# AdaLN block: selective-scan mixer and top-1 routed feed-forward over eight batches

A Trainium2 kernel in raw Bass, and a series of changes to it. Each change is traced through the code, then its result is given.

A front section computes the modulation, layer statistics, projections and convolution of all eight batches, keeping `xs_all` and `zs_all` in SBUF. Then `run_steps` runs ten steps of eight slots `k`; step i prepares batch i + 1, scans batch i, mixes batch j = i - 1, runs expert tiles 2 to 11 of batch f = i - 2 and, in slot 7, tiles 0 and 1 of batch j. The tensor engine fills PSUM banks 0 to 3 for the scan, 4 and 5 for hidden tiles and the mask, 6 for `net_out` and 7 for the shared `misc`. The scalar engine makes decays, ReLU tiles in `g_ring` and normalised tokens, the vector engine scans and takes statistics, and the pool engine adds and subtracts. Each engine has its own instruction stream, and only counting semaphores, compared with per-batch totals, order one engine against another.

## The kernel

This version passes the check below.

~~~python
from contextlib import ExitStack
import numpy as np
import concourse.bass as bass
from concourse import mybir
FP32 = mybir.dt.float32
FP32R = mybir.dt.float32r
BF16 = mybir.dt.bfloat16
ALU = mybir.AluOpType
ACT = mybir.ActivationFunctionType
AX = mybir.AxisListType.X
BATCH, T, D = 8, 512, 128
STATES, RANK, HIDDEN, EXPERTS = 16, 64, 512, 2
NETS = EXPERTS + 1
CHUNKS = T // 128
HCH = HIDDEN // 128
TILES = NETS * HCH
PER_UNIT = 2
UNITS = STATES // PER_UNIT
ADDS = UNITS - 1
HALF = 32
LN_EPS, DT_EPS, GATE_FLOOR = 1e-5, 1e-5, 0.25
RING = 4
G_RING = 3
COLS = {}
_at = 0
for _name, _n in (("conv", 3), ("b_dt", 1), ("a_log", STATES), ("d", 1), ("b1", TILES), ("b2", NETS),
                  ("c", BATCH), ("gate", EXPERTS)):
    COLS[_name] = (_at, _at + _n)
    _at += _n
N_COLS = _at
SLOT_TILES = [[2], [3, 4], [5], [6, 7], [8, 9], [10], [11], [0, 1]]
MASK_AFTER = SLOT_TILES[0][-1]
assert MASK_AFTER < HCH - 1 and sorted(sum(SLOT_TILES, [])) == list(range(TILES))
MISC_ORDER = [("c", -1), ("o", -1), ("dt", 1), ("x2t", -1), ("b", 1), ("xn2t", -1), ("gate", -1)]
def adaln_kernel(nc, x, xT, cols, wsq, wmod, wlow, w1, w2, sel, ident, outT):
    ctx = ExitStack()
    with ctx:
        def sb(name, shape, dt=FP32):
            return ctx.enter_context(nc.sbuf_tensor(name, shape, dt))
        def sem(name):
            return ctx.enter_context(nc.semaphore(name))
        cols_sb = sb("cols_sb", [128, N_COLS])
        wsq_sb = sb("wsq_sb", [128, 4 * D])
        wmod_sb = sb("wmod_sb", [128, 6 * D])
        wlow_sb = sb("wlow_sb", [RANK, 4 * D])
        w1_sb = sb("w1_sb", [128, NETS, HIDDEN])
        w2_sb = sb("w2_sb", [128, NETS, HCH, D])
        sel_in = sb("sel_in", [128, STATES])
        ident_sb = sb("ident_sb", [128, 128])
        ident_bf = sb("ident_bf", [128, 128], BF16)
        sel_sb = sb("sel_sb", [128, STATES, 128], FP32R)
        m_dt = sb("m_dt", [128, D])
        m_c = sb("m_c", [128, D])
        a_pos = sb("a_pos", [128, STATES])
        a_neg = sb("a_neg", [128, STATES])
        b2_sum = sb("b2_sum", [128, 1])
        b2_gb = sb("b2_gb", [128, BATCH])
        c_silu = sb("c_silu", [128, BATCH])
        mod = sb("mod", [128, 6, BATCH])
        g_sign = sb("g_sign", [128, 2, BATCH])
        g_size = sb("g_size", [128, 2, BATCH])
        ones_col = sb("ones_col", [128, 1])
        half_neg = sb("half_neg", [128, BATCH * CHUNKS])
        eps_row = sb("eps_row", [128, CHUNKS])
        def col(name, i=0, n=1):
            return cols_sb[:, COLS[name][0] + i:COLS[name][0] + i + n]
        w_xc, w_z = wsq_sb[:, 0:D], wsq_sb[:, D:2 * D]
        w_out = wsq_sb[:, 2 * D:3 * D]
        w_b = wsq_sb[:, 3 * D:4 * D]
        x_res = sb("x_res", [128, BATCH * T])
        xs_all = sb("xs_all", [128, BATCH * T])
        zs_all = sb("zs_all", [128, BATCH * T])
        dt_two = sb("dt_two", [128, 2, T])
        u_two = sb("u_two", [128, 2, T])
        b_two = sb("b_two", [128, 2, T], FP32R)
        x_tok = sb("x_tok", [128, BATCH, CHUNKS, D])
        a_stats = sb("a_stats", [128, BATCH * CHUNKS, 6])
        a_mean = sb("a_mean", [128, BATCH * CHUNKS])
        a_diff = sb("a_diff", [128, BATCH * CHUNKS])
        a_var = sb("a_var", [128, BATCH * CHUNKS])
        a_rstd = sb("a_rstd", [128, BATCH * CHUNKS])
        x_norm = sb("x_norm", [128, 2, CHUNKS, D])
        h1 = sb("h1", [128, 2, T])
        conv = sb("conv", [128, 2, T])
        y_sb, attn = h1[:, 0], h1[:, 1]
        x2_norm, x2_tok = x_norm[:, 0], x_tok[:, 0]
        a_ring = sb("a_ring", [128, RING, PER_UNIT, T])
        s_ring = sb("s_ring", [128, RING, PER_UNIT, T])
        s_acc = sb("s_acc", [128, PER_UNIT, T])
        s_sum = sb("s_sum", [128, T])
        dt_abs = sb("dt_abs", [128, T])
        dt_log = sb("dt_log", [128, T])
        dt_pos = sb("dt_pos", [128, T])
        x2_two = sb("x2_two", [128, 2, CHUNKS, 128])
        b_stats = sb("b_stats", [128, CHUNKS, 6])
        b_mv = sb("b_mv", [128, CHUNKS, 2])
        b_var = sb("b_var", [128, CHUNKS])
        b_rstd = sb("b_rstd", [128, CHUNKS])
        mean_two = sb("mean_two", [128, CHUNKS])
        neg_mean = sb("neg_mean", [128, CHUNKS])
        b_shift = sb("b_shift", [128, CHUNKS])
        h2 = sb("h2", [128, NETS, T])
        g_max = sb("g_max", [128, CHUNKS])
        g_sub = sb("g_sub", [128, CHUNKS, EXPERTS])
        g_exp = sb("g_exp", [128, CHUNKS, EXPERTS])
        g_den = sb("g_den", [128, CHUNKS])
        g_inv = sb("g_inv", [128, CHUNKS])
        g_prob = sb("g_prob", [128, CHUNKS, EXPERTS])
        g_first = sb("g_first", [128, CHUNKS], BF16)
        g_ring = sb("g_ring", [128, G_RING, T])
        net_sb = sb("net_sb", [128, T])
        out_sb = sb("out_sb", [128, T])
        bank = ctx.enter_context(nc.psum_tensor("bank", [128, 8, 512], FP32))
        misc = bank[:, 7, :]
        net_out = bank[:, 6, :]
        ld_cols, ld_wsq, ld_wmod, ld_wlow = sem("ld_cols"), sem("ld_wsq"), sem("ld_wmod"), sem("ld_wlow")
        ld_w1, ld_w2, ld_sel, ld_ident, ld_xT = sem("ld_w1"), sem("ld_w2"), sem("ld_sel"), sem("ld_ident"), sem("ld_xT")
        ld_x = [sem("ld_x_0"), sem("ld_x_1"), sem("ld_x_2_3"), sem("ld_x_4_5"), sem("ld_x_6_7")]
        consts_set, sel_done, ident_done, cond_done = sem("consts_set"), sem("sel_done"), sem("ident_done"), sem("cond_done")
        mod_mm, low_mm, mod_done, low_done = sem("mod_mm"), sem("low_mm"), sem("mod_done"), sem("low_done")
        a_exp_done, a_done, mod_step = sem("a_exp_done"), sem("a_done"), sem("mod_step")
        a_stats_done, a_sum_done = sem("a_stats_done"), sem("a_sum_done")
        a_rstd_done = sem("a_rstd_done")
        a_norm_done, a_norm_pool = sem("a_norm_done"), sem("a_norm_pool")
        a_xt_done, a_h_done = sem("a_xt_done"), sem("a_h_done")
        xc_mm, z_mm, conv_mid, conv_done = sem("xc_mm"), sem("z_mm"), sem("conv_mid"), sem("conv_done")
        zs_done, xs_done = sem("zs_done"), sem("xs_done")
        b_mm, b_hi, b_lo, dt_mm = sem("b_mm"), sem("b_hi"), sem("b_lo"), sem("dt_mm")
        dt_act, dt_relu, dt_done, u_done = sem("dt_act"), sem("dt_relu"), sem("dt_done"), sem("u_done")
        b_cast, decay_done, bu_done, scan_done = sem("b_cast"), sem("decay_done"), sem("bu_done"), sem("scan_done")
        units_added, sum_done = sem("units_added"), sem("sum_done")
        c_mm, cs_done, y_done, o_mm, attn_done, x2_done = (sem("c_mm"), sem("cs_done"), sem("y_done"), sem("o_mm"),
                                                           sem("attn_done"), sem("x2_done"))
        x2t_mm, b_stats_done, b_mv_done = sem("x2t_mm"), sem("b_stats_done"), sem("b_mv_done")
        x2_tok_done = sem("x2_tok_done")
        b_var_done, b_rstd_done, b_norm_done = sem("b_var_done"), sem("b_rstd_done"), sem("b_norm_done")
        xn2t_mm, h2_done = sem("xn2t_mm"), sem("h2_done")
        gate_mm, gate_dve, gate_exp = sem("gate_mm"), sem("gate_dve"), sem("gate_exp")
        mask_mm, first_done, second_done = sem("mask_mm"), sem("first_done"), sem("second_done")
        net_scaled = sem("net_scaled")
        hid_mm, hid_done, net_mm = sem("hid_mm"), sem("hid_done"), sem("net_mm")
        out_done, stored = sem("out_done"), sem("stored")
        MISC_FREED = {"b": (b_lo, 1, 1), "gate": (gate_dve, 6, 2), "c": (cs_done, 1, 1), "o": (attn_done, 1, 1),
                      "dt": (dt_act, 3, 1), "x2t": (x2_tok_done, 1, 1),
                      "xn2t": (h2_done, 1, 1)}
        def seq(tile, b):
            return tile[:, bass.ds(b * T, T)]
        def settled(eng):
            eng.wait_ge(consts_set, 4)
        def hidden_bank(parity, t):
            return bank[:, 4 + (parity + t + (t > MASK_AFTER)) % 2]
        def mask_bank(parity):
            return bank[:, 4 + (parity + MASK_AFTER + 1) % 2]
        def units_released(i, k):
            k -= RING
            if k < 0:
                i, k = i - 1, k + UNITS
            return ADDS * i + max(k, 1)
        def stages(i):
            if not isinstance(i, int):
                return dict.fromkeys(("prepare", "scan", "mix", "experts"), True)
            return {n: 0 <= i + o < BATCH for n, o in
                    (("prepare", 1), ("scan", 0), ("mix", -1), ("experts", -2))}
        FIRST_LOOPED, END_LOOPED = 3, BATCH - 1
        GROUPS = [(0, 1), (1, 2), (2, 4), (4, 6), (6, 8)]
        assert GROUPS[-1][1] == BATCH
        def run_steps(eng, step):
            for i in range(FIRST_LOOPED):
                step(i, i % 2)
            with eng.Fori(0, (END_LOOPED - FIRST_LOOPED) // 2) as q:
                for half in range(2):
                    step(FIRST_LOOPED + half + 2 * q, (FIRST_LOOPED + half) % 2)
            for i in range(END_LOOPED, BATCH + 2):
                step(i, i % 2)
        block = ctx.enter_context(nc.Block())
        @block.sync
        def _(sp):
            x_v = x.rearrange("b (c p) d -> p b c d", p=128)
            for (first, end), loaded in zip(GROUPS, ld_x):
                sp.dma_start(x_tok[:, first:end], x_v[:, first:end]).then_inc(loaded, 16)
                if first == 0:
                    sp.dma_start(ident_sb[:], ident).then_inc(ld_ident, 16)
                    sp.dma_start(wsq_sb[:], wsq).then_inc(ld_wsq, 16)
            sp.dma_start(wlow_sb[:], wlow).then_inc(ld_wlow, 16)
            sp.dma_start(x_res[:], xT).then_inc(ld_xT, 16)
            sp.dma_start(w1_sb[:], w1).then_inc(ld_w1, 16)
            sp.dma_start(w2_sb[:], w2).then_inc(ld_w2, 16)
            with sp.Fori(0, BATCH) as b:
                sp.wait_ge(out_done, b + 1)
                sp.dma_start(outT[:, bass.ds(b * T, T)], out_sb[:]).then_inc(stored, 16)
            sp.wait_ge(stored, 16 * BATCH)
        @block.tensor
        def _(pe):
            pe.wait_ge(ld_wmod, 16)
            pe.wait_ge(cond_done, 1)
            for m in range(6):
                last = nc.tensor.matmul(bank[:, 2, m * BATCH:(m + 1) * BATCH], wmod_sb[:, m * D:(m + 1) * D], c_silu[:],
                                        start=True, stop=True)
            last.then_inc(mod_mm, 1)
            def transposes(b, par, normalised, count):
                pe.wait_ge(normalised, count)
                if not isinstance(b, int) or b >= 2:
                    pe.wait_ge(a_h_done, b - 1)
                for c in range(CHUNKS):
                    last = nc.tensor.transpose(bank[:, 4 + par, c * 128:(c + 1) * 128], x_norm[:, par, c], ident_sb[:])
                last.then_inc(a_xt_done, 1)
            def project(b, par):
                pe.wait_ge(a_h_done, b + 1)
                if not isinstance(b, int) or b >= 2:
                    pe.wait_ge(conv_done, 2 * b - 2)
                nc.tensor.matmul(bank[:, 6 + par], w_xc, h1[:, par], start=True, stop=True).then_inc(xc_mm, 1)
                if not isinstance(b, int) or b >= 2:
                    pe.wait_ge(zs_done, b - 1)
                nc.tensor.matmul(bank[:, par], w_z, h1[:, par], start=True, stop=True).then_inc(z_mm, 1)
            pe.wait_ge(ld_ident, 16)
            transposes(0, 0, a_norm_done, CHUNKS)
            pe.wait_ge(ld_wlow, 16)
            nc.tensor.matmul(bank[:, 3, 0:D], wlow_sb[:, 0:D], wlow_sb[:, D:2 * D], start=True, stop=True)
            nc.tensor.matmul(bank[:, 3, D:2 * D], wlow_sb[:, 2 * D:3 * D], wlow_sb[:, 3 * D:4 * D],
                             start=True, stop=True).then_inc(low_mm, 1)
            pe.wait_ge(ld_wsq, 16)
            transposes(1, 1, a_norm_done, 2 * CHUNKS)
            project(0, 0)
            def pair(q):
                b = 2 * q + 1
                transposes(b + 1, 0, a_norm_done, CHUNKS * (q + 3))
                project(b, 1)
                transposes(b + 2, 1, a_norm_pool, 2 * (q + 1))
                project(b + 1, 0)
            with pe.Fori(0, BATCH // 2 - 2) as q:
                pair(q)
            pe.wait_ge(mod_done, 1)
            pe.wait_ge(low_done, 2)
            pe.wait_ge(xs_done, 1)
            nc.tensor.matmul(bank[:, 2], w_b, seq(xs_all, 0), start=True, stop=True).then_inc(b_mm, 1)
            nc.tensor.matmul(bank[:, 3], m_dt[:], seq(xs_all, 0), start=True, stop=True).then_inc(dt_mm, 1)
            pair(BATCH // 2 - 2)
            project(BATCH - 1, 1)
            pe.wait_ge(zs_done, BATCH)
            pe.wait_ge(dt_relu, 1)
            pe.wait_ge(dt_act, 1)
            pe.wait_ge(sel_done, 1)
            pe.wait_ge(ident_done, 1)
            pe.wait_ge(ld_w1, 16)
            pe.wait_ge(ld_w2, 16)
            def misc_free(user, i):
                names = [n for n, _ in MISC_ORDER]
                at = names.index(user)
                if isinstance(i, int):
                    for n, (name, o) in enumerate(MISC_ORDER):
                        done = min(max(i + o + (n < at), 0), BATCH)
                        if done and name != user:
                            s, per, read = MISC_FREED[name]
                            pe.wait_ge(s, per * (done - 1) + read)
                else:
                    name, o = MISC_ORDER[at - 1]
                    s, per, read = MISC_FREED[name]
                    pe.wait_ge(s, per * (i + o - (at == 0)) + read)
            def step(i, par):
                on = stages(i)
                p, j, f = i + 1, i - 1, i - 2
                def hidden(b, parity, t):
                    if t == 0:
                        pe.wait_ge(h2_done, b + 1)
                    if t == min(HCH, MASK_AFTER + 2):
                        pe.wait_ge(first_done, b + 1)
                    if t == 2 * HCH:
                        pe.wait_ge(second_done, b + 1)
                    n = TILES * b + t - (t != MASK_AFTER + 1)
                    if not isinstance(b, int) or n > 0:
                        pe.wait_ge(hid_done, n)
                    e, m = divmod(t, HCH)
                    nc.tensor.matmul(hidden_bank(parity, t), w1_sb[:, e, m * 128:(m + 1) * 128], h2[:, e],
                                     start=True, stop=True).then_inc(hid_mm, 1)
                def output(b, t):
                    e, m = divmod(t, HCH)
                    if t == 0 and (not isinstance(b, int) or b > 0):
                        pe.wait_ge(net_scaled, b)
                    pe.wait_ge(hid_done, TILES * b + t + 1)
                    nc.tensor.matmul(net_out, w2_sb[:, e, m], g_ring[:, t % G_RING],
                                     start=(t == 0), stop=(t == TILES - 1)).then_inc(net_mm, 1)
                def experts_tiles(b, parity, k):
                    for t in SLOT_TILES[k]:
                        hidden(b, parity, t)
                        if t:
                            output(b, t - 1)
                    if t == TILES - 1:
                        output(b, t)
                for k in range(UNITS):
                    if on["scan"]:
                        if k == 0:
                            pe.wait_ge(b_lo, i + 1)
                        n = UNITS * i + k - 1
                        if not isinstance(i, int) or n > 0:
                            pe.wait_ge(scan_done, n)
                        for s in range(PER_UNIT):
                            last = nc.tensor.matmul(bank[:, PER_UNIT * (k % 2) + s], sel_sb[:, PER_UNIT * k + s],
                                                    b_two[:, par], start=True, stop=True)
                        last.then_inc(b_cast, 1)
                    if k == 1 and on["mix"]:
                        misc_free("c", i)
                        nc.tensor.matmul(misc, m_c[:], seq(xs_all, j), start=True, stop=True).then_inc(c_mm, 1)
                    if k == 2 and on["mix"]:
                        misc_free("o", i)
                        pe.wait_ge(y_done, j + 1)
                        nc.tensor.matmul(misc, w_out, y_sb, start=True, stop=True).then_inc(o_mm, 1)
                    if k == 3 and on["prepare"]:
                        if isinstance(i, int) and i == 0:
                            pe.wait_ge(conv_done, 2 * BATCH)
                            pe.wait_ge(xs_done, BATCH)
                        misc_free("dt", i)
                        nc.tensor.matmul(misc, m_dt[:], seq(xs_all, p), start=True, stop=True).then_inc(dt_mm, 1)
                    if k == 4 and on["mix"]:
                        misc_free("x2t", i)
                        pe.wait_ge(x2_done, j + 1)
                        for c in range(CHUNKS):
                            last = nc.tensor.transpose(misc[:, c * 128:(c + 1) * 128], x2_two[:, 1 - par, c], ident_sb[:])
                        last.then_inc(x2t_mm, 1)
                    if k == 5 and on["prepare"]:
                        misc_free("b", i)
                        nc.tensor.matmul(misc, w_b, seq(xs_all, p), start=True, stop=True).then_inc(b_mm, 1)
                    if k == 6 and on["mix"]:
                        misc_free("xn2t", i)
                        pe.wait_ge(b_norm_done, CHUNKS * j + CHUNKS)
                        for c in range(CHUNKS):
                            last = nc.tensor.transpose(misc[:, c * 128:(c + 1) * 128], x2_norm[:, c], ident_sb[:])
                        last.then_inc(xn2t_mm, 1)
                    if k == 7 and on["mix"]:
                        misc_free("gate", i)
                        for c in range(CHUNKS):
                            last = nc.tensor.matmul(misc[:, EXPERTS * c:EXPERTS * (c + 1)], h2[:, 0, c * 128:(c + 1) * 128],
                                                    col("gate", 0, EXPERTS), start=True, stop=True)
                        last.then_inc(gate_mm, 1)
                    if k < UNITS - 1 and on["experts"]:
                        experts_tiles(f, par, k)
                    if k == 0 and on["experts"]:
                        pe.wait_ge(hid_done, TILES * f + MASK_AFTER)
                        pe.wait_ge(gate_dve, 6 * f + 6)
                        mask = mask_bank(par)
                        for c in range(CHUNKS):
                            last = nc.tensor.matmul(mask[:, c * 128:(c + 1) * 128],
                                                    g_first[:, c:c + 1].to_broadcast([128, 128]), ident_bf[:],
                                                    start=True, stop=True)
                        last.then_inc(mask_mm, 1)
                    if k == UNITS - 1 and on["mix"]:
                        experts_tiles(j, 1 - par, k)
            run_steps(pe, step)
        @block.scalar
        def _(act):
            act.dma_start(cols_sb[:], cols).then_inc(ld_cols, 16)
            act.dma_start(wmod_sb[:], wmod).then_inc(ld_wmod, 16)
            act.dma_start(sel_in[:], sel).then_inc(ld_sel, 16)
            act.wait_ge(ld_cols, 16)
            nc.scalar.activation(c_silu[:], col("c", 0, BATCH), ACT.Silu).then_inc(cond_done, 1)
            act.wait_ge(ld_sel, 16)
            nc.scalar.activation(sel_sb[:], sel_in[:].unsqueeze(2).to_broadcast([128, STATES, 128]), ACT.Copy).then_inc(sel_done, 1)
            def modulate(b, par):
                act.wait_ge(a_xt_done, b + 1)
                if not isinstance(b, int) or b >= 2:
                    act.wait_ge(z_mm, b - 1)
                settled(act)
                nc.scalar.activation(h1[:, par], bank[:, 4 + par], ACT.Identity, bias=mod[:, 0, bass.ds(b, 1)],
                                     scale=mod[:, 1, bass.ds(b, 1)]).then_inc(a_h_done, 1)
            def middle_tap_and_z(b, par):
                act.wait_ge(xc_mm, b + 1)
                if not isinstance(b, int) or b >= 2:
                    act.wait_ge(xs_done, b - 1)
                nc.scalar.activation(conv[:, par], bank[:, 6 + par], ACT.Copy, scale=col("conv", 1)).then_inc(conv_mid, 1)
                act.wait_ge(z_mm, b + 1)
                settled(act)
                nc.scalar.activation(seq(zs_all, b), bank[:, par], ACT.Silu).then_inc(zs_done, 1)
            def silu_conv(b, par):
                act.wait_ge(conv_done, 2 * b + 2)
                settled(act)
                nc.scalar.activation(seq(xs_all, b), conv[:, par], ACT.Silu).then_inc(xs_done, 1)
            def split_b(p, par, projected):
                act.wait_ge(b_mm, p + 1)
                nc.scalar.activation(b_two[:, par], projected, ACT.Copy).then_inc(b_hi, 1)
            def dt_parts(p, projected):
                act.wait_ge(dt_mm, p + 1)
                if not isinstance(p, int) or p > 0:
                    act.wait_ge(dt_done, p)
                nc.scalar.activation(dt_pos[:], projected, ACT.Relu, bias=col("b_dt")).then_inc(dt_relu, 1)
                nc.scalar.activation(dt_abs[:], projected, ACT.Abs, bias=col("b_dt")).then_inc(dt_act, 1)
            def dt_logarithm(p):
                act.wait_ge(dt_act, 3 * p + 1)
                nc.scalar.activation(dt_abs[:], dt_abs[:], ACT.Exp, scale=-1.0).then_inc(dt_act, 1)
                act.wait_ge(dt_act, 3 * p + 2)
                nc.scalar.activation(dt_log[:], dt_abs[:], ACT.Ln, bias=ones_col[:]).then_inc(dt_act, 1)
            def decays(i, k, par):
                if k == 0:
                    act.wait_ge(dt_done, i + 1)
                n = UNITS * i + k - RING + 1
                if not isinstance(i, int) or n > 0:
                    act.wait_ge(scan_done, n)
                for s in range(PER_UNIT):
                    n = PER_UNIT * k + s
                    last = nc.scalar.activation(a_ring[:, k % RING, s, 1:T], dt_two[:, par, 1:T], ACT.Exp,
                                                scale=a_neg[:, n:n + 1])
                last.then_inc(decay_done, 1)
            act.wait_ge(mod_done, 1)
            modulate(0, 0)
            modulate(1, 1)
            middle_tap_and_z(0, 0)
            def pair(q):
                b = 2 * q + 1
                modulate(b + 1, 0)
                middle_tap_and_z(b, 1)
                silu_conv(b - 1, 0)
                modulate(b + 2, 1)
                middle_tap_and_z(b + 1, 0)
                silu_conv(b, 1)
            with act.Fori(0, BATCH // 2 - 2) as q:
                pair(q)
            split_b(0, 0, bank[:, 2])
            pair(BATCH // 2 - 2)
            middle_tap_and_z(BATCH - 1, 1)
            silu_conv(BATCH - 2, 0)
            dt_parts(0, bank[:, 3])
            silu_conv(BATCH - 1, 1)
            nc.scalar.preload_act_table_set("natural_log_exp_and_others")
            dt_logarithm(0)
            nc.scalar.activation(a_pos[:], col("a_log", 0, STATES), ACT.Exp).then_inc(a_exp_done, 1)
            act.wait_ge(a_exp_done, 1)
            nc.scalar.activation(a_neg[:], a_pos[:], ACT.Copy, scale=-1.0).then_inc(a_done, 1)
            act.wait_ge(a_done, 1)
            act.wait_ge(consts_set, 4)
            decays(0, 0, 0)
            def step(i, par):
                on = stages(i)
                p, j, f = i + 1, i - 1, i - 2
                for k in range(UNITS):
                    if k == 7 and on["experts"]:
                        act.wait_ge(net_mm, TILES * f + TILES)
                        if not isinstance(f, int) or f > 0:
                            act.wait_ge(out_done, f)
                        settled(act)
                        nc.scalar.activation(net_sb[:], net_out, ACT.Identity, bias=b2_gb[:, bass.ds(f, 1)],
                                             scale=mod[:, 5, bass.ds(f, 1)]).then_inc(net_scaled, 1)
                    if k == 3 and on["prepare"]:
                        dt_parts(p, misc)
                    if k == 4 and on["mix"]:
                        act.wait_ge(x2t_mm, j + 1)
                        if not isinstance(j, int) or j > 0:
                            act.wait_ge(b_norm_done, CHUNKS * j)
                        nc.scalar.activation(x2_tok.rearrange("p c d -> p (c d)"), misc, ACT.Copy).then_inc(x2_tok_done, 1)
                    if k == 5 and on["prepare"]:
                        split_b(p, 1 - par, misc)
                    if k == 6 and on["mix"]:
                        act.wait_ge(xn2t_mm, j + 1)
                        if not isinstance(j, int) or j > 0:
                            act.wait_ge(second_done, j)
                            act.wait_ge(hid_mm, TILES * j - TILES + HCH)
                        settled(act)
                        nc.scalar.activation(h2[:, 0], misc, ACT.Identity, bias=mod[:, 3, bass.ds(j, 1)],
                                             scale=mod[:, 4, bass.ds(j, 1)]).then_inc(h2_done, 1)
                    if k == 7 and on["mix"]:
                        act.wait_ge(gate_dve, 6 * j + 2)
                        nc.scalar.activation(g_exp[:], g_sub[:], ACT.Exp).then_inc(gate_exp, 1)
                    if on["experts" if k < UNITS - 1 else "mix"]:
                        b, parity = (f, par) if k < UNITS - 1 else (j, 1 - par)
                        for t in SLOT_TILES[k]:
                            act.wait_ge(hid_mm, TILES * b + t + 1)
                            n = TILES * b + t - G_RING + 1
                            if not isinstance(b, int) or n > 0:
                                act.wait_ge(net_mm, n)
                            nc.scalar.activation(g_ring[:, t % G_RING], hidden_bank(parity, t), ACT.Relu,
                                                 bias=col("b1", t)).then_inc(hid_done, 1)
                    if k == 5 and on["mix"]:
                        act.wait_ge(b_rstd_done, 2 * j + 2)
                        for c in range(CHUNKS):
                            nc.scalar.activation(x2_norm[:, c], x2_tok[:, c], ACT.Identity, bias=b_shift[:, c:c + 1],
                                                 scale=b_rstd[:, c:c + 1]).then_inc(b_norm_done, 1)
                    if k == 4 and on["prepare"]:
                        dt_logarithm(p)
                    if k < UNITS - 1 and on["scan"]:
                        decays(i, k + 1, par)
                    if k == UNITS - 1 and on["prepare"]:
                        decays(p, 0, 1 - par)
            run_steps(act, step)
        @block.vector
        def _(dve):
            nc.vector.memset(ones_col[:], 1.0).then_inc(consts_set, 1)
            nc.vector.memset(half_neg[:], -0.5).then_inc(consts_set, 1)
            nc.vector.memset(a_ring[:, :, :, 0:1], 0.0).then_inc(consts_set, 1)
            nc.vector.memset(eps_row[:], LN_EPS).then_inc(consts_set, 1)
            def statistics(n):
                first, end = GROUPS[n]
                dve.wait_ge(ld_x[n], 16)
                for b in range(first, end):
                    for c in range(CHUNKS):
                        last = nc.vector.bn_stats(a_stats[:, CHUNKS * b + c], x_tok[:, b, c])
                last.then_inc(a_stats_done, 1)
                g = slice(CHUNKS * first, CHUNKS * end)
                even, odd = a_stats[:, g, 0:3], a_stats[:, g, 3:6]
                dve.wait_ge(a_stats_done, n + 1)
                nc.vector.tensor_tensor(a_mean[:, g], even[:, :, 1], odd[:, :, 1], ALU.add)
                nc.vector.tensor_tensor(a_diff[:, g], even[:, :, 1], odd[:, :, 1], ALU.subtract)
                nc.vector.tensor_tensor(a_var[:, g], even[:, :, 2], odd[:, :, 2], ALU.add).then_inc(a_sum_done, 1)
                dve.wait_ge(a_sum_done, 3 * n + 1)
                nc.vector.tensor_scalar(a_mean[:, g], a_mean[:, g], 0.5, None, ALU.mult)
                nc.vector.tensor_scalar(a_var[:, g], a_var[:, g], 1.0 / D, LN_EPS, ALU.mult, ALU.add)
                nc.vector.scalar_tensor_tensor(a_diff[:, g], a_diff[:, g], 0.25, a_diff[:, g],
                                               ALU.mult, ALU.mult).then_inc(a_sum_done, 1)
                dve.wait_ge(a_sum_done, 3 * n + 2)
                nc.vector.tensor_tensor(a_var[:, g], a_var[:, g], a_diff[:, g], ALU.add).then_inc(a_sum_done, 1)
            def normalise(b, par):
                if not isinstance(b, int) or b >= 2:
                    dve.wait_ge(a_xt_done, b - 1)
                for c in range(CHUNKS):
                    stat = bass.ds(b * CHUNKS + c, 1)
                    nc.vector.tensor_scalar(x_norm[:, par, c], x_tok[:, bass.ds(b, 1), c], a_mean[:, stat],
                                            a_rstd[:, stat], ALU.subtract, ALU.mult).then_inc(a_norm_done, 1)
            def convolve(b, par):
                xc = bank[:, 6 + par]
                dve.wait_ge(conv_mid, b + 1)
                nc.vector.scalar_tensor_tensor(conv[:, par, 1:T], xc[:, 0:T - 1], col("conv", 0), conv[:, par, 1:T],
                                               ALU.mult, ALU.add).then_inc(conv_done, 1)
                dve.wait_ge(conv_done, 2 * b + 1)
                nc.vector.scalar_tensor_tensor(conv[:, par, 0:T - 1], xc[:, 1:T], col("conv", 2), conv[:, par, 0:T - 1],
                                               ALU.mult, ALU.add).then_inc(conv_done, 1)
            def b_low(p, par, projected):
                dve.wait_ge(b_hi, p + 1)
                low = b_two[HALF:2 * HALF, par]
                nc.vector.tensor_tensor(low, projected[HALF:2 * HALF], low, ALU.subtract).then_inc(b_lo, 1)
            def dt_sum(p, par):
                dve.wait_ge(dt_relu, p + 1)
                dve.wait_ge(dt_act, 3 * p + 3)
                nc.vector.scalar_tensor_tensor(dt_two[:, par], dt_log[:], DT_EPS, dt_pos[:],
                                               ALU.add, ALU.add).then_inc(dt_done, 1)
            statistics(0)
            dve.wait_ge(a_rstd_done, 1)
            normalise(0, 0)
            statistics(1)
            dve.wait_ge(mod_mm, 1)
            mps = bank[:, 2, 0:6 * BATCH].rearrange("p (m b) -> p m b", b=BATCH)
            nc.vector.tensor_copy(mod[:], mps).then_inc(mod_step, 1)
            nc.vector.tensor_tensor(b2_sum[:], col("b2", 0), col("b2", 1), ALU.add).then_inc(mod_step, 1)
            dve.wait_ge(mod_step, 2)
            gates, scales = mod[:, 2:6:3], mod[:, 1:5:3]
            nc.vector.tensor_scalar(scales, scales, 1.0, None, ALU.add).then_inc(mod_step, 1)
            nc.vector.tensor_scalar(g_sign[:], gates, 0.0, 2.0, ALU.is_ge, ALU.mult).then_inc(mod_step, 1)
            nc.vector.tensor_scalar(g_size[:], gates, -1.0, GATE_FLOOR, ALU.mult, ALU.max).then_inc(mod_step, 1)
            nc.vector.tensor_tensor(b2_sum[:], b2_sum[:], col("b2", 2), ALU.add).then_inc(mod_step, 1)
            dve.wait_ge(mod_step, 6)
            nc.vector.tensor_tensor(g_size[:], gates, g_size[:], ALU.max).then_inc(mod_step, 1)
            dve.wait_ge(mod_step, 7)
            nc.vector.scalar_tensor_tensor(gates, g_sign[:], -1.0, g_size[:], ALU.add, ALU.mult).then_inc(mod_step, 1)
            dve.wait_ge(mod_step, 8)
            nc.vector.tensor_scalar(b2_gb[:], mod[:, 5], b2_sum[:], None, ALU.mult).then_inc(mod_done, 1)
            dve.wait_ge(a_rstd_done, 2)
            normalise(1, 1)
            statistics(2)
            dve.wait_ge(low_mm, 1)
            nc.vector.tensor_copy(m_dt[:], bank[:, 3, 0:D]).then_inc(low_done, 1)
            nc.vector.tensor_copy(m_c[:], bank[:, 3, D:2 * D]).then_inc(low_done, 1)
            dve.wait_ge(ld_ident, 16)
            nc.vector.tensor_copy(ident_bf[:], ident_sb[:]).then_inc(ident_done, 1)
            for b in range(0, BATCH, 2):
                group = b // 2 + 2
                if b + 2 < BATCH:
                    dve.wait_ge(a_rstd_done, group + 1)
                    normalise(b + 2, 0)
                convolve(b, 0)
                if b + 4 < BATCH:
                    statistics(group + 1)
                convolve(b + 1, 1)
            b_low(0, 0, bank[:, 2])
            dt_sum(0, 0)
            dve.wait_ge(dt_done, 1)
            nc.vector.tensor_tensor(u_two[:, 0], dt_two[:, 0], seq(xs_all, 0), ALU.mult).then_inc(u_done, 1)
            def step(i, par):
                on = stages(i)
                p, j, f = i + 1, i - 1, i - 2
                for k in range(UNITS):
                    pair = bank[:, PER_UNIT * (k % 2):PER_UNIT * (k % 2) + PER_UNIT]
                    if on["scan"]:
                        if k == 0:
                            dve.wait_ge(u_done, i + 1)
                        dve.wait_ge(b_cast, UNITS * i + k + 1)
                        u_rep = u_two[:, par].unsqueeze(1).to_broadcast([128, PER_UNIT, T])
                        nc.vector.tensor_tensor(pair, pair, u_rep, ALU.mult).then_inc(bu_done, 1)
                    if k == 1 and on["mix"]:
                        dve.wait_ge(c_mm, j + 1)
                        dve.wait_ge(sum_done, j + 1)
                        nc.vector.tensor_tensor(y_sb, misc, s_sum[:], ALU.mult).then_inc(cs_done, 1)
                        dve.wait_ge(cs_done, j + 1)
                        nc.vector.scalar_tensor_tensor(y_sb, seq(xs_all, j), col("d"), y_sb,
                                                       ALU.mult, ALU.add).then_inc(y_done, 1)
                    if k == 2 and on["mix"]:
                        dve.wait_ge(o_mm, j + 1)
                        nc.vector.scalar_tensor_tensor(attn, misc, mod[:, 2, bass.ds(j, 1)], seq(zs_all, j),
                                                       ALU.mult, ALU.mult).then_inc(attn_done, 1)
                    if k == 5 and on["prepare"]:
                        b_low(p, 1 - par, misc)
                    if k == 4 and on["mix"]:
                        dve.wait_ge(x2_tok_done, j + 1)
                        for c in range(CHUNKS):
                            nc.vector.bn_stats(b_stats[:, c], x2_tok[:, c]).then_inc(b_stats_done, 1)
                        dve.wait_ge(b_stats_done, CHUNKS * j + CHUNKS)
                        nc.vector.tensor_tensor(mean_two[:], b_stats[:, :, 1], b_stats[:, :, 4], ALU.add).then_inc(b_mv_done, 1)
                        for c in range(CHUNKS):
                            nc.vector.bn_aggr(b_mv[:, c], b_stats[:, c]).then_inc(b_mv_done, 1)
                    if k == 5 and on["prepare"]:
                        dt_sum(p, 1 - par)
                    if k == 7 and on["mix"]:
                        scores = misc[:, 0:EXPERTS * CHUNKS].rearrange("p (c e) -> p c e", e=EXPERTS)
                        dve.wait_ge(gate_mm, j + 1)
                        nc.vector.tensor_reduce(g_max[:], scores, AX, ALU.max).then_inc(gate_dve, 1)
                        dve.wait_ge(gate_dve, 6 * j + 1)
                        nc.vector.tensor_tensor(g_sub[:], scores, g_max[:].unsqueeze(2).to_broadcast([128, CHUNKS, EXPERTS]),
                                                ALU.subtract).then_inc(gate_dve, 1)
                    if on["scan"]:
                        dve.wait_ge(bu_done, UNITS * i + k + 1)
                        dve.wait_ge(decay_done, UNITS * i + k + 1)
                        n = units_released(i, k)
                        if not isinstance(i, int) or UNITS * i + k >= RING:
                            dve.wait_ge(units_added, n)
                        nc.vector.tensor_tensor_scan(
                            s_ring[:, k % RING].rearrange("p s t -> p (s t)"),
                            a_ring[:, k % RING].rearrange("p s t -> p (s t)"),
                            pair.rearrange("p s t -> p (s t)"), 0.0, ALU.mult, ALU.add).then_inc(scan_done, 1)
                    if k == 0 and on["experts"]:
                        dve.wait_ge(mask_mm, f + 1)
                        nc.vector.tensor_tensor(h2[:, 1], mask_bank(par), h2[:, 0],
                                                ALU.mult).then_inc(first_done, 1)
                    if k == 7 and on["mix"]:
                        dve.wait_ge(gate_exp, j + 1)
                        nc.vector.tensor_reduce(g_den[:], g_exp[:], AX, ALU.add).then_inc(gate_dve, 1)
                        dve.wait_ge(gate_dve, 6 * j + 3)
                        nc.vector.reciprocal(g_inv[:], g_den[:]).then_inc(gate_dve, 1)
                        dve.wait_ge(gate_dve, 6 * j + 4)
                        nc.vector.tensor_tensor(g_prob[:], g_exp[:], g_inv[:].unsqueeze(2).to_broadcast([128, CHUNKS, EXPERTS]),
                                                ALU.mult).then_inc(gate_dve, 1)
                        dve.wait_ge(gate_dve, 6 * j + 5)
                        nc.vector.tensor_tensor(g_first[:], g_prob[:, :, 0], g_prob[:, :, 1], ALU.is_ge).then_inc(gate_dve, 1)
            run_steps(dve, step)
        @block.gpsimd
        def _(pool):
            pool.wait_ge(consts_set, 4)
            def rstd(n):
                first, end = GROUPS[n]
                g = slice(CHUNKS * first, CHUNKS * end)
                pool.wait_ge(a_sum_done, 3 * n + 3)
                nc.gpsimd.tensor_tensor(a_rstd[:, g], a_var[:, g], half_neg[:, g], ALU.pow).then_inc(a_rstd_done, 1)
            def normalise(n):
                b = 2 * n + 3
                tokens = bass.ds(CHUNKS * b, CHUNKS)
                pool.wait_ge(a_xt_done, 2 * n + 2)
                nc.gpsimd.tensor_tensor(x_norm[:, 1], x_tok[:].rearrange("p b c d -> p (b c) d")[:, tokens],
                                        a_mean[:, tokens].unsqueeze(2).to_broadcast([128, CHUNKS, D]),
                                        ALU.subtract).then_inc(a_norm_pool, 1)
                pool.wait_ge(a_norm_pool, 2 * n + 1)
                nc.gpsimd.tensor_tensor(x_norm[:, 1], x_norm[:, 1],
                                        a_rstd[:, tokens].unsqueeze(2).to_broadcast([128, CHUNKS, D]),
                                        ALU.mult).then_inc(a_norm_pool, 1)
            rstd(0)
            rstd(1)
            for group in range(2, len(GROUPS)):
                rstd(group)
                pool.wait_ge(a_rstd_done, group + 1)
                normalise(group - 2)
            def make_u(p, par):
                pool.wait_ge(dt_done, p + 1)
                nc.gpsimd.tensor_tensor(u_two[:, par], dt_two[:, par], seq(xs_all, p), ALU.mult).then_inc(u_done, 1)
            pool.wait_ge(ld_xT, 16)
            def step(i, par):
                on = stages(i)
                p, j, f = i + 1, i - 1, i - 2
                for k in range(UNITS):
                    if k == 4 and on["mix"]:
                        pool.wait_ge(b_mv_done, (CHUNKS + 1) * (j + 1))
                        if not isinstance(j, int) or j > 0:
                            pool.wait_ge(b_norm_done, CHUNKS * j)
                        nc.gpsimd.tensor_tensor(b_var[:], b_mv[:, :, 1], eps_row[:], ALU.add)
                        nc.gpsimd.tensor_tensor(neg_mean[:], mean_two[:], half_neg[:, 0:CHUNKS], ALU.mult).then_inc(b_var_done, 1)
                        pool.wait_ge(b_var_done, j + 1)
                        nc.gpsimd.tensor_tensor(b_rstd[:], b_var[:], half_neg[:, 0:CHUNKS], ALU.pow).then_inc(b_rstd_done, 1)
                        pool.wait_ge(b_rstd_done, 2 * j + 1)
                        nc.gpsimd.tensor_tensor(b_shift[:], neg_mean[:], b_rstd[:], ALU.mult).then_inc(b_rstd_done, 1)
                    if k == 2 and on["mix"]:
                        pool.wait_ge(attn_done, j + 1)
                        if not isinstance(j, int) or j > 1:
                            pool.wait_ge(out_done, j - 1)
                        nc.gpsimd.tensor_tensor(x2_two[:, 1 - par].rearrange("p c t -> p (c t)"), attn, seq(x_res, j),
                                                ALU.add).then_inc(x2_done, 1)
                    if on["scan"] and k:
                        pool.wait_ge(scan_done, UNITS * i + k + 1)
                        n = ADDS * i + k - 1
                        if not isinstance(i, int) or n > 0:
                            pool.wait_ge(units_added, n)
                        if k == 1 and (not isinstance(i, int) or i > 0):
                            pool.wait_ge(sum_done, i)
                        into = s_ring[:, 0] if k == 1 else s_acc[:]
                        nc.gpsimd.tensor_tensor(s_acc[:], into, s_ring[:, k % RING], ALU.add).then_inc(units_added, 1)
                    if k == 0 and on["experts"]:
                        pool.wait_ge(first_done, f + 1)
                        nc.gpsimd.tensor_tensor(h2[:, 2], h2[:, 0], h2[:, 1], ALU.subtract).then_inc(second_done, 1)
                    if k == 5 and on["prepare"]:
                        make_u(p, 1 - par)
                if on["scan"]:
                    pool.wait_ge(units_added, ADDS * i + ADDS)
                    if not isinstance(i, int) or i > 0:
                        pool.wait_ge(cs_done, i)
                    nc.gpsimd.tensor_tensor(s_sum[:], s_acc[:, 0], s_acc[:, 1], ALU.add).then_inc(sum_done, 1)
                if on["experts"]:
                    pool.wait_ge(net_scaled, f + 1)
                    if not isinstance(f, int) or f > 0:
                        pool.wait_ge(stored, 16 * f)
                    nc.gpsimd.tensor_tensor(out_sb[:], net_sb[:], x2_two[:, par].rearrange("p c t -> p (c t)"),
                                            ALU.add).then_inc(out_done, 1)
            run_steps(pool, step)
def kernel(**inputs):
    import concourse.bacc as bacc
    from concourse.bass_utils import run_bass_kernel_spmd
    g = {k: np.asarray(v) for k, v in inputs.items()}
    def put(a):
        return np.ascontiguousarray(a)
    x = g["L0_attn_x"]
    w_x = g["L0_attn_W_x"]
    zeros = np.zeros((D, HALF - STATES), np.float32)
    b_rows = w_x[RANK:RANK + STATES].T
    w_c_pad = np.zeros((RANK, 2 * D), np.float32)
    w_c_pad[:STATES, :D] = w_x[RANK + STATES:]
    w_c_pad[:STATES, D:] = g["L0_attn_W_C"].T
    w1 = np.stack([g["L0_ffn_sw1"], *g["L0_ffn_w1"]], 1)
    w2 = np.stack([g["L0_ffn_sw2"], *g["L0_ffn_w2"]], 0)
    b1 = np.stack([g["L0_ffn_sb1"], *g["L0_ffn_b1"]], 0)
    b2 = np.stack([g["L0_ffn_sb2"], *g["L0_ffn_b2"]], 0)
    sel = np.zeros((128, STATES), np.float32)
    for n in range(STATES):
        sel[n, n] = sel[HALF + n, n] = 1.0
    arrays = {
        "x": x,
        "xT": x.reshape(BATCH * T, D).T,
        "cols": np.concatenate([g["L0_attn_conv_w"], g["L0_attn_b_dt"][:, None], g["L0_attn_A_log"],
                                g["L0_attn_D_param"][:, None], b1.reshape(TILES, 128).T, b2.T, g["L0_c"].T,
                                g["L0_ffn_gate_w"].T], 1),
        "wsq": np.concatenate([g["L0_attn_W_in"].T, g["L0_attn_W_out"].T, b_rows, zeros, b_rows, zeros,
                               np.zeros((D, 128 - 2 * HALF), np.float32)], 1),
        "wmod": g["L0_wmod"],
        "wlow": np.concatenate([w_x[:RANK], g["L0_attn_W_dt"].T, w_c_pad], 1),
        "w1": w1,
        "w2": w2.reshape(NETS, HCH, 128, D).transpose(2, 0, 1, 3),
        "sel": sel,
        "ident": np.eye(128, dtype=np.float32),
    }
    nc = bacc.Bacc("TRN2", target_bir_lowering=False, num_devices=1)
    arrays = {f"in_{k}": put(v) for k, v in arrays.items()}
    aps = [nc.dram_tensor(k, v.shape, mybir.dt.from_np(v.dtype), kind="ExternalInput").ap() for k, v in arrays.items()]
    outT = nc.dram_tensor("outT", (D, BATCH * T), FP32, kind="ExternalOutput").ap()
    adaln_kernel(nc, *aps, outT)
    r = run_bass_kernel_spmd(nc, [arrays], core_ids=[0])
    return put(r.results[0]["outT"].reshape(D, BATCH, T).transpose(1, 2, 0))
~~~

## The check

Each version is built for the chip and then run in the instruction-level simulator with its race detector on. The run must end, and the outputs must be finite and agree with the reference within bounds. A version can fail by a data race (a PSUM bank conflict among them), a semaphore race, a deadlock, NaN or inf, wrong values, a read of memory that it has not written, or a refusal by the build. The simulator fills memory that was never written with NaN and refuses most reads of bytes that still belong to an earlier tile.

## Change 1, to the kernel above

~~~diff
--- before.py
+++ after.py
@@ -45,6 +45,8 @@
         wlow_sb = sb("wlow_sb", [RANK, 4 * D])
         w1_sb = sb("w1_sb", [128, NETS, HIDDEN])
         w2_sb = sb("w2_sb", [128, NETS, HCH, D])
+        w1_high = sb("w1_high", [128, HIDDEN], FP32R)
+        w1_low = sb("w1_low", [128, HIDDEN], FP32R)
         sel_in = sb("sel_in", [128, STATES])
         ident_sb = sb("ident_sb", [128, 128])
         ident_bf = sb("ident_bf", [128, 128], BF16)
@@ -100,6 +102,8 @@
         neg_mean = sb("neg_mean", [128, CHUNKS])
         b_shift = sb("b_shift", [128, CHUNKS])
         h2 = sb("h2", [128, NETS, T])
+        h2_high = sb("h2_high", [128, T], FP32R)
+        h2_low = sb("h2_low", [128, T], FP32R)
         g_max = sb("g_max", [128, CHUNKS])
         g_sub = sb("g_sub", [128, CHUNKS, EXPERTS])
         g_exp = sb("g_exp", [128, CHUNKS, EXPERTS])
@@ -137,12 +141,13 @@
         xn2t_mm, h2_done = sem("xn2t_mm"), sem("h2_done")
         gate_mm, gate_dve, gate_exp = sem("gate_mm"), sem("gate_dve"), sem("gate_exp")
         mask_mm, first_done, second_done = sem("mask_mm"), sem("first_done"), sem("second_done")
-        net_scaled = sem("net_scaled")
+        net_scaled, h2_low_done = sem("net_scaled"), sem("h2_low_done")
+        w1_high_done, w1_low_done = sem("w1_high_done"), sem("w1_low_done")
         hid_mm, hid_done, net_mm = sem("hid_mm"), sem("hid_done"), sem("net_mm")
         out_done, stored = sem("out_done"), sem("stored")
         MISC_FREED = {"b": (b_lo, 1, 1), "gate": (gate_dve, 6, 2), "c": (cs_done, 1, 1), "o": (attn_done, 1, 1),
                       "dt": (dt_act, 3, 1), "x2t": (x2_tok_done, 1, 1),
-                      "xn2t": (h2_done, 1, 1)}
+                      "xn2t": (h2_done, 2, 2)}
         def seq(tile, b):
             return tile[:, bass.ds(b * T, T)]
         def settled(eng):
@@ -241,6 +246,7 @@
             pe.wait_ge(dt_act, 1)
             pe.wait_ge(sel_done, 1)
             pe.wait_ge(ident_done, 1)
+            pe.wait_ge(w1_low_done, 1)
             pe.wait_ge(ld_w1, 16)
             pe.wait_ge(ld_w2, 16)
             def misc_free(user, i):
@@ -261,7 +267,7 @@
                 p, j, f = i + 1, i - 1, i - 2
                 def hidden(b, parity, t):
                     if t == 0:
-                        pe.wait_ge(h2_done, b + 1)
+                        pe.wait_ge(h2_low_done, b + 1)
                     if t == min(HCH, MASK_AFTER + 2):
                         pe.wait_ge(first_done, b + 1)
                     if t == 2 * HCH:
@@ -270,8 +276,14 @@
                     if not isinstance(b, int) or n > 0:
                         pe.wait_ge(hid_done, n)
                     e, m = divmod(t, HCH)
-                    nc.tensor.matmul(hidden_bank(parity, t), w1_sb[:, e, m * 128:(m + 1) * 128], h2[:, e],
-                                     start=True, stop=True).then_inc(hid_mm, 1)
+                    rows = slice(m * 128, (m + 1) * 128)
+                    out = hidden_bank(parity, t)
+                    if e == 0:
+                        nc.tensor.matmul(out, w1_high[:, rows], h2_high[:], start=True, stop=False)
+                        nc.tensor.matmul(out, w1_low[:, rows], h2_high[:], start=False, stop=False)
+                        nc.tensor.matmul(out, w1_high[:, rows], h2_low[:], start=False, stop=True).then_inc(hid_mm, 1)
+                    else:
+                        nc.tensor.matmul(out, w1_sb[:, e, rows], h2[:, e], start=True, stop=True).then_inc(hid_mm, 1)
                 def output(b, t):
                     e, m = divmod(t, HCH)
                     if t == 0 and (not isinstance(b, int) or b > 0):
@@ -327,6 +339,7 @@
                         last.then_inc(xn2t_mm, 1)
                     if k == 7 and on["mix"]:
                         misc_free("gate", i)
+                        pe.wait_ge(h2_done, 2 * j + 2)
                         for c in range(CHUNKS):
                             last = nc.tensor.matmul(misc[:, EXPERTS * c:EXPERTS * (c + 1)], h2[:, 0, c * 128:(c + 1) * 128],
                                                     col("gate", 0, EXPERTS), start=True, stop=True)
@@ -418,6 +431,8 @@
             silu_conv(BATCH - 2, 0)
             dt_parts(0, bank[:, 3])
             silu_conv(BATCH - 1, 1)
+            act.wait_ge(ld_w1, 16)
+            nc.scalar.activation(w1_high[:], w1_sb[:, 0], ACT.Copy).then_inc(w1_high_done, 1)
             nc.scalar.preload_act_table_set("natural_log_exp_and_others")
             dt_logarithm(0)
             nc.scalar.activation(a_pos[:], col("a_log", 0, STATES), ACT.Exp).then_inc(a_exp_done, 1)
@@ -449,11 +464,13 @@
                     if k == 6 and on["mix"]:
                         act.wait_ge(xn2t_mm, j + 1)
                         if not isinstance(j, int) or j > 0:
+                            act.wait_ge(h2_low_done, j)
                             act.wait_ge(second_done, j)
                             act.wait_ge(hid_mm, TILES * j - TILES + HCH)
                         settled(act)
-                        nc.scalar.activation(h2[:, 0], misc, ACT.Identity, bias=mod[:, 3, bass.ds(j, 1)],
-                                             scale=mod[:, 4, bass.ds(j, 1)]).then_inc(h2_done, 1)
+                        for h in (h2_high[:], h2[:, 0]):
+                            nc.scalar.activation(h, misc, ACT.Identity, bias=mod[:, 3, bass.ds(j, 1)],
+                                                 scale=mod[:, 4, bass.ds(j, 1)]).then_inc(h2_done, 1)
                     if k == 7 and on["mix"]:
                         act.wait_ge(gate_dve, 6 * j + 2)
                         nc.scalar.activation(g_exp[:], g_sub[:], ACT.Exp).then_inc(gate_exp, 1)
@@ -664,6 +681,8 @@
                 pool.wait_ge(dt_done, p + 1)
                 nc.gpsimd.tensor_tensor(u_two[:, par], dt_two[:, par], seq(xs_all, p), ALU.mult).then_inc(u_done, 1)
             pool.wait_ge(ld_xT, 16)
+            pool.wait_ge(w1_high_done, 1)
+            nc.gpsimd.tensor_tensor(w1_low[:], w1_sb[:, 0], w1_high[:], ALU.subtract).then_inc(w1_low_done, 1)
             def step(i, par):
                 on = stages(i)
                 p, j, f = i + 1, i - 1, i - 2
@@ -684,6 +703,11 @@
                             pool.wait_ge(out_done, j - 1)
                         nc.gpsimd.tensor_tensor(x2_two[:, 1 - par].rearrange("p c t -> p (c t)"), attn, seq(x_res, j),
                                                 ALU.add).then_inc(x2_done, 1)
+                    if k == 6 and on["mix"]:
+                        pool.wait_ge(h2_done, 2 * j + 2)
+                        if not isinstance(j, int) or j > 0:
+                            pool.wait_ge(hid_mm, TILES * j - TILES + HCH)
+                        nc.gpsimd.tensor_tensor(h2_low[:], h2[:, 0], h2_high[:], ALU.subtract).then_inc(h2_low_done, 1)
                     if on["scan"] and k:
                         pool.wait_ge(scan_done, UNITS * i + k + 1)
                         n = ADDS * i + k - 1
~~~

The change computes the shared network's first-layer tiles as three FP32R matmuls over `w1_high`, `w1_low`, `h2_high` and `h2_low`, with the low parts made on the pool engine. Two things are to be checked: whether every wait on `h2_done` counts two increments per batch, and whether `h2_high` and `h2_low` are rewritten only after all reads of the previous batch's values have finished.

The loop `for h in (h2_high[:], h2[:, 0]):` adds twice to `h2_done`, which therefore stands at 2j + 2 after batch j. The pool engine and the gate matmuls wait for `2 * j + 2`. The entry `"xn2t": (h2_done, 2, 2)` makes `misc_free` wait for 2(j + 1), so both reads of `misc` are over. Tile 0 now waits for `h2_low_done`, which the pool engine raises behind its own `2 * j + 2`. Every wait counts two per batch.

Batch j - 1's `h2_high` is read by the matmuls of tiles 0 to 3 and by the pool subtraction. Of each of these tiles only the third matmul raises `hid_mm`, and the Trainium skill's page "TensorE: Matmul & The Clock Gate" says that matmuls complete in program order. So `act.wait_ge(hid_mm, TILES * j - TILES + HCH)` covers all their reads, and `act.wait_ge(h2_low_done, j)` covers the subtraction. `h2_low` is read by tiles 0 to 3 alone, and the pool engine waits for the same `hid_mm` count before writing it. Each buffer is rewritten behind its last reader.

Verdict: it passes the check.

Result: the version passed the check.

## Change 2, to the kernel above

~~~diff
--- before.py
+++ after.py
@@ -28,7 +28,7 @@
     COLS[_name] = (_at, _at + _n)
     _at += _n
 N_COLS = _at
-SLOT_TILES = [[2], [3, 4], [5], [6, 7], [8, 9], [10], [11], [0, 1]]
+SLOT_TILES = [[2], [3, 4], [5], [6, 7], [8], [9, 10], [11], [0, 1]]
 MASK_AFTER = SLOT_TILES[0][-1]
 assert MASK_AFTER < HCH - 1 and sorted(sum(SLOT_TILES, [])) == list(range(TILES))
 MISC_ORDER = [("c", -1), ("o", -1), ("dt", 1), ("x2t", -1), ("b", 1), ("xn2t", -1), ("gate", -1)]
@@ -325,12 +325,6 @@
                         for c in range(CHUNKS):
                             last = nc.tensor.transpose(misc[:, c * 128:(c + 1) * 128], x2_norm[:, c], ident_sb[:])
                         last.then_inc(xn2t_mm, 1)
-                    if k == 7 and on["mix"]:
-                        misc_free("gate", i)
-                        for c in range(CHUNKS):
-                            last = nc.tensor.matmul(misc[:, EXPERTS * c:EXPERTS * (c + 1)], h2[:, 0, c * 128:(c + 1) * 128],
-                                                    col("gate", 0, EXPERTS), start=True, stop=True)
-                        last.then_inc(gate_mm, 1)
                     if k < UNITS - 1 and on["experts"]:
                         experts_tiles(f, par, k)
                     if k == 0 and on["experts"]:
@@ -344,6 +338,12 @@
                         last.then_inc(mask_mm, 1)
                     if k == UNITS - 1 and on["mix"]:
                         experts_tiles(j, 1 - par, k)
+                    if k == 7 and on["mix"]:
+                        misc_free("gate", i)
+                        for c in range(CHUNKS):
+                            last = nc.tensor.matmul(misc[:, EXPERTS * c:EXPERTS * (c + 1)], h2[:, 0, c * 128:(c + 1) * 128],
+                                                    col("gate", 0, EXPERTS), start=True, stop=True)
+                        last.then_inc(gate_mm, 1)
             run_steps(pe, step)
         @block.scalar
         def _(act):
@@ -446,6 +446,11 @@
                         nc.scalar.activation(x2_tok.rearrange("p c d -> p (c d)"), misc, ACT.Copy).then_inc(x2_tok_done, 1)
                     if k == 5 and on["prepare"]:
                         split_b(p, 1 - par, misc)
+                    if k == 5 and on["mix"]:
+                        act.wait_ge(b_rstd_done, 2 * j + 2)
+                        for c in range(CHUNKS):
+                            nc.scalar.activation(x2_norm[:, c], x2_tok[:, c], ACT.Identity, bias=b_shift[:, c:c + 1],
+                                                 scale=b_rstd[:, c:c + 1]).then_inc(b_norm_done, 1)
                     if k == 6 and on["mix"]:
                         act.wait_ge(xn2t_mm, j + 1)
                         if not isinstance(j, int) or j > 0:
~~~

The change regroups `SLOT_TILES`, issues the gate matmuls after `experts_tiles` at `k == 7`, and adds an `x2_norm` block ahead of the expert tiles on the scalar engine. Two things are to be checked: whether no wait ahead of the gate matmuls depends on `gate_mm` itself, and whether `b_norm_done` rises per batch by the `CHUNKS` that its waiters count.

At `k == 7` the tensor engine now runs `experts_tiles(j, 1 - par, k)` first. With tile 1 comes `output(b, t - 1)`, which waits for `hid_done` of 12j + 1. The scalar engine gives that increment behind `act.wait_ge(gate_dve, 6 * j + 2)`, and the vector engine raises `gate_dve` behind `dve.wait_ge(gate_mm, j + 1)`. The gate matmuls stand behind that `output`, so the wait does depend on `gate_mm`: a circle, closing in step 1.

The same step breaks two slots earlier. The diff adds an `x2_norm` block at `k == 5`, and the old block stays. With j = 0 and f = -1 no tiles run between them. The second block's only wait, `act.wait_ge(b_rstd_done, 2 * j + 2)`, is already met, and it does not wait for the first block's `b_norm_done`. Each `x2_norm[:, c]` is written twice with no semaphore wait between the two writes: a data race. The values are equal, so this overwrite alone changes no number. The count is wrong too: 8 per batch, so at j = 1 the transposes' wait for 8 is met by batch 0.

Verdict: it fails with a data race.

Result: the version failed with a data race.

~~~text
RaceCondition: Single-core race (core 0)
WRITE(x_norm) without proper synchronization with prior op WRITE(x_norm) which is Activation instruction #84, but this WRITE is only synchronized with Activation instructions through #79.
Prior Instruction I-1344 : ACT Activation wait:S[b_rstd_done]>=2 out=[dt.float32@x_norm_set:[[1024, 128], [1, 128]]] in=[dt.float32@x_tok_set:[[4096, 128], [1, 128]], dt.float32@b_shift_set:[[4, 128], [1, 1]], dt.float32@b_rstd_set:[[4, 128], [1, 1]], 0] func=ActivationFunctionType.Identity  update:S[b_norm_done]++1
[cut]
~~~

## Change 3, to the kernel above

~~~diff
--- before.py
+++ after.py
@@ -28,7 +28,7 @@
     COLS[_name] = (_at, _at + _n)
     _at += _n
 N_COLS = _at
-SLOT_TILES = [[2], [3, 4], [5], [6, 7], [8, 9], [10], [11], [0, 1]]
+SLOT_TILES = [[2], [3, 4], [5], [6, 7], [8], [9, 10], [11], [0, 1]]
 MASK_AFTER = SLOT_TILES[0][-1]
 assert MASK_AFTER < HCH - 1 and sorted(sum(SLOT_TILES, [])) == list(range(TILES))
 MISC_ORDER = [("c", -1), ("o", -1), ("dt", 1), ("x2t", -1), ("b", 1), ("xn2t", -1), ("gate", -1)]
@@ -446,6 +446,11 @@
                         nc.scalar.activation(x2_tok.rearrange("p c d -> p (c d)"), misc, ACT.Copy).then_inc(x2_tok_done, 1)
                     if k == 5 and on["prepare"]:
                         split_b(p, 1 - par, misc)
+                    if k == 5 and on["mix"]:
+                        act.wait_ge(b_rstd_done, 2 * j + 2)
+                        for c in range(CHUNKS):
+                            nc.scalar.activation(x2_norm[:, c], x2_tok[:, c], ACT.Identity, bias=b_shift[:, c:c + 1],
+                                                 scale=b_rstd[:, c:c + 1]).then_inc(b_norm_done, 1)
                     if k == 6 and on["mix"]:
                         act.wait_ge(xn2t_mm, j + 1)
                         if not isinstance(j, int) or j > 0:
@@ -466,11 +471,6 @@
                                 act.wait_ge(net_mm, n)
                             nc.scalar.activation(g_ring[:, t % G_RING], hidden_bank(parity, t), ACT.Relu,
                                                  bias=col("b1", t)).then_inc(hid_done, 1)
-                    if k == 5 and on["mix"]:
-                        act.wait_ge(b_rstd_done, 2 * j + 2)
-                        for c in range(CHUNKS):
-                            nc.scalar.activation(x2_norm[:, c], x2_tok[:, c], ACT.Identity, bias=b_shift[:, c:c + 1],
-                                                 scale=b_rstd[:, c:c + 1]).then_inc(b_norm_done, 1)
                     if k == 4 and on["prepare"]:
                         dt_logarithm(p)
                     if k < UNITS - 1 and on["scan"]:
~~~

The change moves tile 9 to the next slot in `SLOT_TILES` and moves the scalar engine's `x2_norm` block ahead of the expert tiles at `k == 5`. Two things are to be checked: whether `b_rstd_done` can reach `2 * j + 2` without the `hid_done` increments that now follow that wait, and whether the tensor and scalar engines still take the tiles in one order.

The pool engine raises `b_rstd_done` at `k == 4`, behind `pool.wait_ge(b_mv_done, (CHUNKS + 1) * (j + 1))`. The vector engine adds those five increments at `k == 4` behind `x2_tok_done`, which the scalar engine raises at `k == 4` ahead of tile 8. Both engines also need scan units 0 to 3, whose decays were issued by `k == 2`. The `x2t_mm` transposes stand ahead of tile 8 and behind tile 7, so they need `hid_done` of 12f + 7 at most. Tiles 9 and 10 give 12f + 10 and 12f + 11. The count is reached without them.

Both engines walk `SLOT_TILES[k]`, so both take 9 and then 10 at `k == 5`. On the tensor engine tile 9, the output of 8 and tile 10 need `hid_done` up to 12f + 9, given at `k == 4`; the output of 9 needs 12f + 10, from the ReLU behind the moved block. That ReLU needs `hid_mm` of 12f + 10 and `net_mm` of 12f + 7; tile 10 needs 12f + 11 and 12f + 8. The outputs of 6 and 7 were issued at `k == 3` and `k == 4`, so the single order holds.

Verdict: it passes the check.

Result: the version passed the check.

## Change 4, on top of change 3

~~~diff
--- before.py
+++ after.py
@@ -387,6 +387,11 @@
                 nc.scalar.activation(dt_abs[:], dt_abs[:], ACT.Exp, scale=-1.0).then_inc(dt_act, 1)
                 act.wait_ge(dt_act, 3 * p + 2)
                 nc.scalar.activation(dt_log[:], dt_abs[:], ACT.Ln, bias=ones_col[:]).then_inc(dt_act, 1)
+            def normalise_x2(j):
+                act.wait_ge(b_rstd_done, 2 * j + 2)
+                for c in range(CHUNKS):
+                    nc.scalar.activation(x2_norm[:, c], x2_tok[:, c], ACT.Identity, bias=b_shift[:, c:c + 1],
+                                         scale=b_rstd[:, c:c + 1]).then_inc(b_norm_done, 1)
             def decays(i, k, par):
                 if k == 0:
                     act.wait_ge(dt_done, i + 1)
@@ -446,22 +451,11 @@
                         nc.scalar.activation(x2_tok.rearrange("p c d -> p (c d)"), misc, ACT.Copy).then_inc(x2_tok_done, 1)
                     if k == 5 and on["prepare"]:
                         split_b(p, 1 - par, misc)
-                    if k == 5 and on["mix"]:
-                        act.wait_ge(b_rstd_done, 2 * j + 2)
-                        for c in range(CHUNKS):
-                            nc.scalar.activation(x2_norm[:, c], x2_tok[:, c], ACT.Identity, bias=b_shift[:, c:c + 1],
-                                                 scale=b_rstd[:, c:c + 1]).then_inc(b_norm_done, 1)
-                    if k == 6 and on["mix"]:
-                        act.wait_ge(xn2t_mm, j + 1)
-                        if not isinstance(j, int) or j > 0:
-                            act.wait_ge(second_done, j)
-                            act.wait_ge(hid_mm, TILES * j - TILES + HCH)
-                        settled(act)
-                        nc.scalar.activation(h2[:, 0], misc, ACT.Identity, bias=mod[:, 3, bass.ds(j, 1)],
-                                             scale=mod[:, 4, bass.ds(j, 1)]).then_inc(h2_done, 1)
                     if k == 7 and on["mix"]:
                         act.wait_ge(gate_dve, 6 * j + 2)
                         nc.scalar.activation(g_exp[:], g_sub[:], ACT.Exp).then_inc(gate_exp, 1)
+                    if k == 5 and on["mix"] and not on["experts"]:
+                        normalise_x2(j)
                     if on["experts" if k < UNITS - 1 else "mix"]:
                         b, parity = (f, par) if k < UNITS - 1 else (j, 1 - par)
                         for t in SLOT_TILES[k]:
@@ -471,6 +465,16 @@
                                 act.wait_ge(net_mm, n)
                             nc.scalar.activation(g_ring[:, t % G_RING], hidden_bank(parity, t), ACT.Relu,
                                                  bias=col("b1", t)).then_inc(hid_done, 1)
+                            if k == 5 and on["mix"] and t == SLOT_TILES[k][0]:
+                                normalise_x2(j)
+                    if k == 6 and on["mix"]:
+                        act.wait_ge(xn2t_mm, j + 1)
+                        if not isinstance(j, int) or j > 0:
+                            act.wait_ge(second_done, j)
+                            act.wait_ge(hid_mm, TILES * j - TILES + HCH)
+                        settled(act)
+                        nc.scalar.activation(h2[:, 0], misc, ACT.Identity, bias=mod[:, 3, bass.ds(j, 1)],
+                                             scale=mod[:, 4, bass.ds(j, 1)]).then_inc(h2_done, 1)
                     if k == 4 and on["prepare"]:
                         dt_logarithm(p)
                     if k < UNITS - 1 and on["scan"]:
~~~

The change puts the `x2_norm` work into `normalise_x2`, called after the first expert tile at `k == 5`, and moves the `h2[:, 0]` activation behind tile 11 at `k == 6`. Two things are to be checked: whether `normalise_x2` runs exactly once for every batch, and whether tile 11's `hid_mm` can arrive without the `h2_done` increment that now follows it.

`on["mix"]` holds in steps 1 to 8. Step 1 has f = -1, so `if k == 5 and on["mix"] and not on["experts"]:` makes its call. In steps 2 to 8 the tile loop runs over `[9, 10]`, and `t == SLOT_TILES[k][0]` is true once, for tile 9. That is one call for each of eight batches, four `b_norm_done` increments apiece. Tile 9 ahead of the call needs `hid_mm` of 12f + 10, whose matmul waits for `hid_done` of 12f + 8; neither needs batch j's `b_norm_done`.

At `k == 6` the tensor engine issues the `xn2t` transposes behind `pe.wait_ge(b_norm_done, CHUNKS * j + CHUNKS)`, a count given at `k == 5`. Tile 11 follows: its matmul waits for `hid_done` of 12f + 10 and raises `hid_mm` to 12f + 12. Batch j's `h2_done` is first awaited at `k == 7`, by `misc_free("gate", i)` and tile 0. The ReLU of tile 11 thus needs nothing that stands behind it. The moved activation then finds `xn2t_mm` of j + 1, raised by transposes ahead of tile 11.

Verdict: it passes the check.

Result: the version passed the check.

## Change 5, on top of change 1

~~~diff
--- before.py
+++ after.py
@@ -28,7 +28,7 @@
     COLS[_name] = (_at, _at + _n)
     _at += _n
 N_COLS = _at
-SLOT_TILES = [[2], [3, 4], [5], [6, 7], [8, 9], [10], [11], [0, 1]]
+SLOT_TILES = [[2], [3, 4], [5, 6], [7, 8], [9], [10], [11], [0, 1]]
 MASK_AFTER = SLOT_TILES[0][-1]
 assert MASK_AFTER < HCH - 1 and sorted(sum(SLOT_TILES, [])) == list(range(TILES))
 MISC_ORDER = [("c", -1), ("o", -1), ("dt", 1), ("x2t", -1), ("b", 1), ("xn2t", -1), ("gate", -1)]
~~~

The change regroups `SLOT_TILES` so that tiles 6 and 8 are each handled one slot earlier. Two things are to be checked: whether the `second_done` wait of tile 8, now at `k == 3`, can be met without work that the tensor engine issues later, and whether `hidden_bank` and `g_ring` entries are reused only after their last readers under the new grouping.

`hidden` waits for `second_done` of b + 1 at tile 8. The pool engine raises it at `k == 0` behind `pool.wait_ge(first_done, f + 1)`, and the vector engine raises `first_done` at `k == 0` behind `mask_mm`, whose matmuls the tensor engine issues at `k == 0`. Tile 4 at `k == 1` waits for `first_done` already. Tile 8 also waits for `hid_done` of 12f + 7, the ReLU of tile 6 at `k == 2`. The output of 7 needs 12f + 8 from `k == 3`, behind `dt_parts`, whose `dt_mm` matmul precedes the tiles. Nothing in the chain is issued later.

The line `n = TILES * b + t - (t != MASK_AFTER + 1)` counts tiles, not slots. Tile 6 shares its bank with tile 4 and waits for 12b + 5; tile 8 shares with tile 6 and waits for 12b + 7. In `g_ring`, tile 6 takes the entry of 3 and waits for `net_mm` of 12b + 4; tile 8 takes the entry of 5 and waits for 12b + 6. Those outputs were issued at `k == 1` and `k == 2`, so every reuse stands behind its last reader.

Verdict: it passes the check.

Result: the version passed the check.

## Change 6, on top of change 3

~~~diff
--- before.py
+++ after.py
@@ -319,6 +319,8 @@
                     if k == 5 and on["prepare"]:
                         misc_free("b", i)
                         nc.tensor.matmul(misc, w_b, seq(xs_all, p), start=True, stop=True).then_inc(b_mm, 1)
+                    if k < UNITS - 1 and on["experts"]:
+                        experts_tiles(f, par, k)
                     if k == 6 and on["mix"]:
                         misc_free("xn2t", i)
                         pe.wait_ge(b_norm_done, CHUNKS * j + CHUNKS)
~~~

The change adds a call of `experts_tiles(f, par, k)` on the tensor engine ahead of the `xn2t` transposes. Two things are to be checked: whether `hid_mm` and `net_mm` rise by exactly `TILES` per batch, and whether the tensor engine can reach the transposes at `k == 6` without a `hid_done` increment that the scalar engine gives only after `xn2t_mm`.

The old call of `experts_tiles(f, par, k)` stays behind the gate matmuls, so tiles 2 to 11 are issued twice. Per batch `hid_mm` rises by 2 + 20 = 22 and `net_mm` by 1 + 22 = 23, where waits count 12. This first bites in step 2, with f = 0 and par = 0, at `k == 0`. Tile 2 lies in bank 4; the first call waits for `hid_done` of 1 and raises `hid_mm` to 3, and `act.wait_ge(hid_mm, TILES * b + t + 1)` releases the scalar engine to read bank 4. The second call waits for `hid_done` of 1 again, already met, and writes bank 4. The end of that read is `hid_done` of 3, which it does not await. The Trainium skill's page "PSUM — Partial Sum Buffer" says that such a pair collides and is not arbitrated.

At `k == 6` the added call's output of tile 11 waits for `hid_done` of 12f + 12. The scalar engine gives it behind `act.wait_ge(xn2t_mm, j + 1)`, and those transposes stand behind that output: a second fault, a deadlock. The bank conflict comes six slots earlier in the step.

Verdict: it fails with a data race.

Result: the version failed with a data race.

~~~text
PsumBankConflict: PSUM bank conflict (core 0): Activation READ(bank) and the earlier PE WRITE(bank) both use PSUM bank 4, partitions 0-31, and nothing orders them: the earlier instruction is PE instruction #116 and engine Activation is only synchronized with PE instructions through #114. Two engines may not access one 2048-byte PSUM bank within the same 32-partition quadrant at the same time, reads included and whether or not their bytes overlap (here partitions 0-127 on PE and 0-127 on Activation): the bank is one single-ported RAM per partition and the hardware does not arbitrate. On trn2 the NEFF runs to completion and NRT reports TRAINIUM_NC_ERROR_TYPE_PSUM_COLLISION (NRT_EXEC_COMPLETED_WITH_ERR, code 1004), a colliding read can return corrupted data and a colliding Activation or DVE write is mostly dropped; measured for every pairing of a PE write, an Activation read or write and a DVE read or write in one block, clean across quadrants and across banks. Order the two with a semaphore wait, or put them on different banks. (neuron-cc's scheduler fences such pairs, in a pass concourse does not run; Tile serializes the accesses to each PSUM bank.)
[cut]
~~~
